# A change to a kernel

A Trainium2 kernel in raw Bass. Each change is traced through the code before it is run; then its result is given, and at the end why.

## The kernel

This version passes the check below. Parts that the changes do not touch are left out, as marked.

~~~python
from contextlib import ExitStack
import numpy as np
import concourse.bass as bass
from concourse import mybir
ALU = mybir.AluOpType
ACT = mybir.ActivationFunctionType
AX = mybir.AxisListType.X
F32 = mybir.dt.float32
F32R = mybir.dt.float32r
F16 = mybir.dt.float16
BF16 = mybir.dt.bfloat16
# ... lines 12 to 17 stand in the diff
    H0, _, KS = conv_w.shape
    D0 = E // H0
    H1, D1 = 8, E // 8
    F = W_fc.shape[0]
    NX, _, HID = W1.shape
    T = S // P
    C = E // P
    FC = F // P
    HC = HID // P
    G = 2
    TG = T // G
    N = S // G
    TILES = H0 * T
    NK = H0 - 1
    NMOD = 6 * E
# ... lines 33 to 39 stand in the diff
    NBK = (TOP * B * S + NX * (BLK - 1)) // BLK
    TRASH = NX * REGION
    ROWS = TRASH + (NBK - TOP * B * S // BLK + 1) * BLK
# ... lines 43 to 48 stand in the diff
            return ctx.enter_context(nc.sbuf_tensor(name, shape, dt))
        def sem(name):
            return ctx.enter_context(nc.semaphore(name))
        ident = sb("ident", [P, P])
# ... lines 53 to 55 left out
        eps_ln = sb("eps_ln", [P, 1])
        WqT0 = sb("WqT0", [P, C, E])
        WkT0 = sb("WkT0", [P, C, E])
        WvT0 = sb("WvT0", [P, C, E])
        WoT0 = sb("WoT0", [P, C, E])
# ... lines 61 to 76 left out
        X = sb("X", [P, T, E])
        MOD = sb("MOD", [P, 2, 6, E])
        Hn = sb("Hn", [P, T, E])
        hT = sb("hT", [P, C, S])
# ... lines 81 to 85 left out
        stats = sb("stats", [P, T, 6])
        mv = sb("mv", [P, T, 2])
        std = sb("std", [P, T])
        rstd = sb("rstd", [P, T])
# ... lines 90 to 96 stand in the diff
        pool_tick = sb("pool_tick", [P, T])
# ... lines 98 to 101 left out
        before = sb("before", [P, P], BF16)
        every = sb("every", [P, P], BF16)
        chosen = sb("chosen", [P, T, NX], BF16)
        place = sb("place", [P, TOP * T], U32)
        place_all = sb("place_all", [P, B, TOP * T])
        weight_all = sb("weight_all", [P, B, TOP * T])
        region = sb("region", [P, NX])
        free_row = sb("free_row", [P, NX])
# ... lines 110 to 116 stand in the diff
            if len(shape) == 1:
                return flat
            if len(shape) == 2:
                return flat.rearrange("p (a b) -> p a b", b=shape[1])
# ... lines 121 to 127 stand in the diff
        stage_mod = [at(26 + 12 * l, C, NMOD) for l in range(2)]
        QT = at(0, C, S)
# ... lines 130 to 134 left out
        A = at(32, T, E)
# ... lines 136 to 138 left out
        Kt_hi = [at(16 + 8 * i, C, S, space=split) for i in range(2)]
        Kt_lo = [at(32 + 8 * i, C, S, space=split) for i in range(2)]
        Kt = [Hn[:, :, :].rearrange("p (c a) e -> p c (a e)", c=C), hT[:, :, :]]
# ... lines 142 to 153 stand in the diff
        kT = [hT[:, 1, i * E:(i + 1) * E].rearrange("p (c n) -> p c n", c=C) for i in range(3)]
        qexps = [at(40 + 4 * i, C, 4, P) for i in range(2)]
# ... lines 156 to 159 left out
        H3 = at(16, T, E)
# ... lines 161 to 192 left out
        bank = [ctx.enter_context(nc.psum_tensor(f"bank{i}", [P, 512], F32)) for i in range(4)]
        score_a = ctx.enter_context(nc.psum_tensor("score_a", [P, 1024], F32))
        score_b = ctx.enter_context(nc.psum_tensor("score_b", [P, 1024], F32))
        scores = [score_a, score_b]
        wide = [score_a[:, 0:512], score_a[:, 512:1024], score_b[:, 0:512], score_b[:, 512:1024]]
# ... lines 198 to 207 left out
        s_modcp = sem("s_modcp")
# ... lines 209 to 215 stand in the diff
        s_std = sem("s_std")
        s_h = sem("s_h")
        s_hT_ps = sem("s_hT_ps")
        s_hT = sem("s_hT")
# ... lines 220 to 224 left out
        s_k0 = sem("s_k0")
# ... lines 226 to 237 left out
        s_att = sem("s_att")
        s_at_ps = sem("s_at_ps")
        s_at = sem("s_at")
# ... lines 241 to 243 left out
        s_fc = sem("s_fc")
# ... lines 245 to 251 stand in the diff
        s_neg = sem("s_neg")
# ... lines 253 to 258 left out
        s_zero = sem("s_zero")
# ... lines 260 to 305 left out
        for i, (_, dst, slot) in enumerate(square_weights):
            blocks = [stage_sq[i][:, oc, ic * P:(ic + 1) * P] for ic in range(C) for oc in range(C)]
            wt_banks.append((blocks, dst[:, :, :] if slot is None else dst[:, :, slot * E:(slot + 1) * E]))
        for ic in range(C):
            for half in range(2):
                blocks = [stage_fc[:, 4 * half + k, ic * P:(ic + 1) * P] for k in range(4)]
                wt_banks.append((blocks, WfcT[:, ic:ic + 1, half * 512:(half + 1) * 512]))
        for pair in range(FC // 2):
            blocks = [stage_proj[:, oc, f * P:(f + 1) * P] for f in (2 * pair, 2 * pair + 1) for oc in range(C)]
# ... lines 315 to 320 stand in the diff
        def _(sp):
            for i, (w, _, _) in enumerate(square_weights):
                sp.dma_start(stage_sq[i], w.rearrange("(o p) i -> p o i", p=P)).then_inc(s_load, 16)
            sp.dma_start(stage_fc, W_fc.rearrange("(o p) i -> p o i", p=P)).then_inc(s_load, 16)
            sp.dma_start(stage_proj, W_proj.rearrange("(o p) i -> p o i", p=P)).then_inc(s_load, 16)
            sp.dma_start(Wg_sb[:, :, :], Wg.rearrange("(c p) x -> p c x", p=P)).then_inc(s_load, 16)
# ... lines 327 to 356 stand in the diff
                    sp.wait_ge(s_w12_lo, 2 * k - 2)
                for i, w in enumerate((W1, W2)):
                    sp.dma_start(W12s[s][:, C * i:C * i + C, :],
                                 w[e].rearrange("(c p) h -> p c h", p=P)).then_inc(s_w12[s], 16)
                return e
            def block_rows(k, s, wait):
                row = sp.value_load(table[0:1, 1, bass.ds(k, 1)], min_val=0, max_val=ROWS - BLK)
# ... lines 364 to 381 left out
            sp.wait_ge(s_modrow, 1)
            for l in range(2):
# ... lines 384 to 402 stand in the diff
            fetch_block(1, 1, False, False)
            for b in range(B - 1):
                sp.dma_start(XF[b], res_dram[b]).then_inc(s_fin_in, 16)
            for b in range(B):
                sp.dma_start(gb_rows[:, b, :],
                             mod_rows_dram[1, b, 5 * E:6 * E].partition_broadcast(P)).then_inc(s_fin_in, 16)
# ... lines 409 to 423 left out
        def _(pool):
# ... lines 425 to 445 left out
            def tick(m):
                return nc.gpsimd.tensor_tensor(pool_tick[:, m:m + 1], ident[:, 0:1], ident[:, 0:1], ALU.mult)
            def convolve_keys(b, h, i):
                for c in range(C):
                    pool.wait_ge(s_ktap, b * (NK * C) + (h - 1) * C + c + 1)
                    tick(0)
                    for t in (1, 2):
                        nc.gpsimd.tensor_scalar(tap, K_raw[:, c, t:t + S], filt_h[i][:, c, t:t + 1], None, ALU.mult)
                        nc.gpsimd.drain()
                        last = nc.gpsimd.tensor_tensor(Kt[i][:, c, :], Kt[i][:, c, :], tap, ALU.add)
                        if t == 2:
                            last.then_inc(s_kt, 1)
                        nc.gpsimd.drain()
# ... lines 459 to 463 left out
            def split_v(b, h, i):
# ... lines 465 to 471 left out
                nc.gpsimd.tensor_tensor(part[2], V_rest, part[1], ALU.subtract).then_inc(s_vhead, 1)
            def prepare_head(b, h, i, ahead):
                split_keys(b, h + 1, 1 - i)
                pool.wait_ge(s_pv, b * TILES + h * T + 1)
                tick(1)
                split_v(b, h + 1, 1 - i)
# ... lines 478 to 497 stand in the diff
                nc.gpsimd.drain()
# ... lines 499 to 541 left out
        def _(pe):
            mm = nc.tensor.matmul
# ... lines 544 to 562 left out
            for i, (blocks, _) in enumerate(wt_banks):
                if i >= 4:
                    pe.wait_ge(s_wt_sb, i - 3)
                for k, blk in enumerate(blocks):
# ... lines 567 to 589 stand in the diff
                    else:
# ... lines 591 to 625 left out
            def attention_head(b, h, i, last_head):
                for qt in range(T):
                    transpose_probs(b, h, qt)
                    if qt + 2 < T:
# ... lines 630 to 635 stand in the diff
                if j < T:
                    if ready is not None:
                        pe.wait_ge(ready, need)
                    if j >= 2:
                        pe.wait_ge(s_at, n + j - 1)
                    for c in range(C):
                        last = nc.tensor.transpose(bank[j % 2][:, c * P:(c + 1) * P], src[:, c * P:(c + 1) * P],
                                                   ident[:, :])
                    last.then_inc(s_at_ps, 1)
            def project_out_mm(b, layer, j, srcT, WoT):
# ... lines 646 to 652 left out
                    last.then_inc(s_op, 1)
# ... lines 654 to 660 stand in the diff
                        pe.wait_ge(s_relu, b * (G * FC) + n - 3)
# ... lines 662 to 664 left out
                    last.then_inc(s_fc, 1)
# ... lines 666 to 672 stand in the diff
                            last = mm(bank[2 + i][:, k * E:(k + 1) * E], hid[:, f, j * P:(j + 1) * P],
# ... lines 674 to 680 stand in the diff
                        pe.wait_ge(s_p1sb, b * T + j - 1)
# ... lines 682 to 726 left out
            def three(dst, w_hi, w_lo, x_hi, x_lo, start, stop):
                mm(dst, w_hi, x_hi, start=start, stop=False)
# ... lines 729 to 735 stand in the diff
                                  start=(c == 0), stop=(c == C - 1))
                last.then_inc(s_logit, 1)
                pe.wait_ge(s_onehot, b + 1)
                mm(bank[3][:, 0:T * NX], before[:, :], chosen[:, :, :].rearrange("p t x -> p (t x)"),
                   start=True, stop=False)
                for j in range(T - 1):
                    mm(bank[3][:, (j + 1) * NX:T * NX].rearrange("p (t x) -> p t x", x=NX), every[:, :],
                       chosen[:, j:j + 1, :].to_broadcast([P, T - 1 - j, NX]), start=False, stop=(j == T - 2))
                for j in range(T):
                    last = mm(bank[3][:, T * NX:(T + 1) * NX], every[:, :], chosen[:, j, :],
                              start=(j == 0), stop=(j == T - 1))
                last.then_inc(s_rank, 1)
            def block_rows(k, s, seen, reused):
                pe.wait_ge(s_xr[s], seen)
# ... lines 750 to 792 left out
            def experts():
# ... lines 794 to 798 left out
                with pe.Fori(1, (NBK - 3) // 2) as pair:
                    for s in range(2):
# ... lines 801 to 809 stand in the diff
                score_tile(b, 0, 0, 0)
                score_tile(b, 0, 0, 1)
                with pe.Fori(0, H0 // 2 - 1) as pair:
                    for i in range(2):
# ... lines 814 to 822 stand in the diff
                    transpose_norm(b, 1, g)
# ... lines 824 to 850 left out
        def _(act):
            def copy(dst, src):
                return nc.scalar.activation(dst, src, ACT.Copy)
# ... lines 854 to 868 left out
            for l in range(2):
                for n in range(3):
                    act.wait_ge(s_modps, 3 * l + n + 1)
                    copy(mod_rows[:, l, n * 512:(n + 1) * 512], wide[n + 1][0:B, :]).then_inc(s_modcp, 1)
            for i, (_, dst) in enumerate(wt_banks):
                act.wait_ge(s_wt_ps, i + 1)
# ... lines 875 to 881 stand in the diff
                roots(b, k, g)
# ... lines 883 to 890 stand in the diff
                copy(filt_h[i][:, :, :], filt[:, :, bass.ds(h, 1), :].rearrange("p c h t -> p c (h t)"))
            def first_tap(h, i, c):
                nc.scalar.activation(Kt[i][:, c, :], K_raw[:, c, 0:S], ACT.Copy,
                                     scale=filt[:, c, bass.ds(h, 1), 0]).then_inc(s_ktap, 1)
            def exponentials(b, h, qt):
                act.wait_ge(s_max, b * TILES + h * T + qt + 1)
                nc.scalar.activation(SC[qt % 2], scores[qt % 2][:, :], ACT.Exp,
                                     bias=exp_bias[:, qt % 2:qt % 2 + 1]).then_inc(s_exp, 1)
# ... lines 899 to 904 stand in the diff
                                             bank[half][:, :], ACT.Copy, scale=PSCALE).then_inc(s_pt_hi, 1)
                    if qt + 1 < T:
# ... lines 907 to 912 stand in the diff
                        if qt < C:
                            first_tap(h + 2, i, qt)
                    if not last_head and 3 <= qt < 3 + C:
                        act.wait_ge(s_kt, b * (NK * C) + h * C + (qt - 3) + 1)
                        keys_hi(b, h + 1, 1 - i, qt - 3)
            def project_out(b, layer, j, srcT):
                n = b * 2 * T + layer * T
                act.wait_ge(s_at_ps, n + j + 1)
                if j >= 2:
                    act.wait_ge((s_op_even, s_op)[j % 2], b * T + layer * (T // 2) + j // 2)
                copy(srcT[j % 2].rearrange("p a b -> p (a b)"), bank[j % 2][:, 0:E]).then_inc(s_at, 1)
            def ffn(b, g):
                for f in range(FC + 1):
                    n = g * FC + f
                    if f < FC:
                        act.wait_ge(s_fc, b * (G * FC) + n + 1)
                        if n >= 2:
                            act.wait_ge(s_hid, b * (G * FC) + n - 1)
                        nc.scalar.activation(relu[n % 2], wide[n % 4], ACT.Relu).then_inc(s_relu, 1)
                    if f > 0:
                        act.wait_ge(s_relu, b * (G * FC) + n)
                        if g == 1 and f == 1:
                            act.wait_ge(s_y, b * 4 + 2)
# ... lines 936 to 944 stand in the diff
                    if k < TG:
                        act.wait_ge(s_p1, b * T + j + 1)
                        copy(T1[:, j, :], scores[j % 2][:, :]).then_inc(s_p1sb, 1)
# ... lines 948 to 1015 left out
            def weigh_first(n):
                act.wait_ge(s_yg[n % RING], 16 * TOP * (n // RING + 1))
                if n >= 2:
# ... lines 1019 to 1029 stand in the diff
                    else:
                        dst, bias = QT[:, oc, g * N:(g + 1) * N], bq_col
                    nc.scalar.activation(dst, wide[u % 4], ACT.Identity, bias=bias[:, oc:oc + 1]).then_inc(s_qk_act, 1)
                nc.scalar.drain()
                for c in range(C):
                    copy(Q_hi[:, c, :], QT[:, c, :]).then_inc(s_q_hi, 1)
                for c in range(C):
                    act.wait_ge(s_k0, b * C + c + 1)
                    keys_hi(b, 0, 0, c)
                filter_head(1, 1)
                nc.scalar.drain()
# ... lines 1041 to 1053 stand in the diff
                    roots(b, 1, g)
# ... lines 1055 to 1082 left out
        def _(dve):
# ... lines 1084 to 1117 left out
            def row(l, m, n):
# ... lines 1119 to 1131 stand in the diff
                V_.drain()
                for j in range(g * TG, (g + 1) * TG):
                    last = V_.bn_aggr(mv[:, j, :], stats[:, j, :])
                last.then_inc(s_var, 1)
                V_.drain()
# ... lines 1137 to 1149 stand in the diff
                    V_.tensor_scalar(Kt[0][:, c, :], K_raw[:, c, 0:S], filt[:, c, 0, 0:1], None, ALU.mult)
# ... lines 1151 to 1158 left out
            def largest(b, h, qt, after=None):
# ... lines 1160 to 1165 left out
                    dve.wait_ge(s_pv, after)
# ... lines 1167 to 1175 stand in the diff
                        last = V_.scalar_tensor_tensor(out=PT_lo[:, ks, :].rearrange("p a b -> p (a b)"),
                                                       in0=bank[half][:, :], scalar=PSCALE,
                                                       in1=PT_hi[:, ks, :].rearrange("p a b -> p (a b)"),
                                                       op0=ALU.mult, op1=ALU.subtract)
                    last.then_inc(s_pt_lo, 1)
                    if qt + 2 < T:
                        largest(b, h, qt + 2, after=t + 1)
                    elif not last_head:
# ... lines 1184 to 1190 stand in the diff
                    V_.reciprocal(row_inv[:, qt, bass.ds(h, 1)], pv[:, 0:1])
                    if last_head:
                        V_.drain()
# ... lines 1194 to 1199 stand in the diff
                    dve.wait_ge(s_op, b * T + layer * (T // 2) + i + 1)
                    V_.tensor_tensor(buf, bank[2 + i % 2][:, :].rearrange("p (k e) -> p k e", k=2),
                                     bias[:, :].unsqueeze(1).to_broadcast([P, 2, E]), ALU.add).then_inc(s_op_used, 1)
                    V_.drain()
                    V_.tensor_tensor(buf, buf, row(layer, 2, 2), ALU.mult)
                    V_.drain()
                    V_.tensor_tensor(X[:, js, :], X[:, js, :], buf, ALU.add)
                    V_.drain()
                    if i % 2 == 1:
# ... lines 1209 to 1225 stand in the diff
            def activate1(b, g):
# ... lines 1227 to 1233 left out
                for k in range(TG):
                    j = g * TG + k
                    V_.scalar_tensor_tensor(out=T1[:, j, 0:2 * E], in0=T1[:, j, 0:2 * E], scalar=0.0, in1=EX[:, k, :],
                                            op0=ALU.max, op1=ALU.add).then_inc(s_elu, 1)
                V_.drain()
# ... lines 1239 to 1245 stand in the diff
                    r = slice(32 * h, 32 * h + 32)
                    last = V_.tensor_copy(qexps[j % 2][r, :, h, :], wide[j % 2][r, 0:E].rearrange("p (c n) -> p c n", c=C))
# ... lines 1248 to 1282 left out
            def router(b):
                L, eq, one1, L2, one2, cmb = gate
# ... lines 1285 to 1317 left out
                V_.tensor_tensor(weight_all[:, bass.ds(b, 1), T:2 * T].rearrange("p a t -> p (a t)"), top[:, 3, :],
                                 top[:, 6, :], ALU.mult)
                V_.reciprocal(weight_all[:, bass.ds(b, 1), 0:T].rearrange("p a t -> p (a t)"), top[:, 5, :])
                dve.wait_ge(s_rank, b + 1)
                V_.tensor_tensor(L, bank[3][:, 0:T * NX].rearrange("p (t x) -> p t x", x=NX),
                                 free_row[:, :].unsqueeze(1).to_broadcast([P, T, NX]), ALU.add)
                V_.drain()
                V_.tensor_tensor(free_row[:, :], free_row[:, :], bank[3][:, T * NX:(T + 1) * NX], ALU.add)
                V_.tensor_tensor(eq, L, one1, ALU.mult)
                V_.tensor_tensor(cmb, L, one2, ALU.mult)
                V_.drain()
                for k, rows in enumerate((eq, cmb)):
# ... lines 1330 to 1421 left out
            def combine(n):
# ... lines 1423 to 1425 left out
                V_.scalar_tensor_tensor(out=y, in0=y, scalar=weight_all[:, b, T + j:T + j + 1], in1=weighed[n % 2],
                                        op0=ALU.mult, op1=ALU.add)
                V_.drain()
# ... lines 1429 to 1437 stand in the diff
                V_.drain()
# ... lines 1439 to 1443 left out
                for c in range(C):
                    dve.wait_ge(s_kt_hi, b * (H0 * C) + c + 1)
                    V_.tensor_tensor(Kt_lo[0][:, c, :], Kt[0][:, c, :], Kt_hi[0][:, c, :].bitcast(F32),
                                     ALU.subtract).then_inc(s_kt_lo, 1)
                for u in range(8, 12):
                    j = 2 * (u - 8)
# ... lines 1450 to 1461 stand in the diff
                    norm(b, 2, g)
                for g in range(G):
# ... lines 1464 to 1485 left out
def kernel(**inputs):
# ... lines 1487 to 1492 left out
    for name in _INS:
        a = _np.ascontiguousarray(inputs[name])
        arrays[f"in_{name}_dram"] = a
        args.append(nc.dram_tensor(f"in_{name}_dram", a.shape, _mybir.dt.from_np(a.dtype), kind="ExternalInput").ap())
    for i, (shape, dtype) in enumerate(_OUTS):
        dt = _mybir.dt.from_np(_np.dtype(dtype))
        args.append(nc.dram_tensor(f"out_{i}_dram", shape, dt, kind="ExternalOutput").ap())
# ... lines 1500 to 1503 left out
~~~

## The check

Each version is built for the chip and then run in the instruction-level simulator with its race detector on. The run must end, and the outputs must be finite and agree with the reference within bounds. A version can fail by a data race, a semaphore race, a deadlock, NaN or inf, wrong values, a read of memory that it has not written, or a refusal by the build. The simulator fills memory that was never written with NaN and refuses most reads of bytes that still belong to an earlier tile.

## Change 1, to the kernel above

~~~diff
--- before.py
+++ after.py
@@ -12,6 +12,25 @@
 U32 = mybir.dt.uint32
 I32 = mybir.dt.int32
 P = 128
+def spike_levels(steps, beta, threshold):
+    def spikes(y):
+        mem, n = np.float32(0), 0
+        for _ in range(steps):
+            reset = np.float32(mem - threshold > 0)
+            mem = np.float32(np.float32(np.float32(beta * mem) + y) - np.float32(reset * threshold))
+            n += int(mem - threshold > 0)
+        return n
+    levels = []
+    for k in range(1, steps + 1):
+        lo, hi = (int(np.array([v], np.float32).view(np.int32)[0]) for v in (0.0, 2.0 * float(threshold)))
+        while hi - lo > 1:
+            mid = (lo + hi) // 2
+            if spikes(np.array([mid], np.int32).view(np.float32)[0]) < k:
+                lo = mid
+            else:
+                hi = mid
+        levels.append(float(np.array([lo], np.int32).view(np.float32)[0]))
+    return levels
 def adaln_two_layer_kernel(nc, query, Wq0, bq0, Wk0, bk0, Wv0, bv0, Wo0, bo0, conv_w, conv_b, W_fc, W_proj, c0, wmod0,
                            Wq1, bq1, Wk1, bk1, Wv1, bv1, Wu1, bu1, Wo1, bo1, scale1, Wg, W1, W2, W3, c1, wmod1, out):
     B, S, E = query.shape
@@ -33,7 +52,8 @@
     VP = 3
     VW = 1 + VP * D0
     PSCALE = float(2 ** 15)
-    NLN = 4
+    NLN = 3
+    STEPS, BETA, THRESHOLD = 5, np.float32(0.9), np.float32(1.0)
     TOP = 2
     BLK = 2 * P
     REGION = B * S + BLK
@@ -43,6 +63,7 @@
     mod_rows_dram = nc.dram_tensor("mod_rows_scratch", (2, B, NMOD), F32, kind="Internal").ap()
     routed_dram = nc.dram_tensor("routed_rows_scratch", (ROWS, E), F32, kind="Internal").ap()
     expert_dram = nc.dram_tensor("expert_rows_scratch", (NBK * BLK, E), F32, kind="Internal").ap()
+    heads_dram = nc.dram_tensor("heads_scratch", (B, S, E), F32, kind="Internal").ap()
     resid_dram = nc.dram_tensor("residual_scratch", (B, S, E), F32, kind="Internal").ap()
     with ExitStack() as ctx:
         def sb(name, shape, dt=F32):
@@ -90,7 +111,6 @@
         V_head = [sb(f"V_head{i}", [P, T, VW], BF16) for i in range(2)]
         exp_bias = sb("exp_bias", [P, 2])
         row_inv = sb("row_inv", [P, T, H0])
-        x_next1 = sb("x_next1", [P, 2, 2 * E])
         KV = [sb(f"KV{i}", [P, C, P]) for i in range(2)]
         kv_new = sb("kv_new", [P, C, P])
         V_rest = kv_new[:, 0, :].rearrange("p (t d) -> p t d", d=D0)
@@ -110,7 +130,9 @@
         count = sb("count", [P, NBK])
         KB = 256
         work = sb("work", [P, 52 * KB + 16])
-        split = sb("split", [P, 64 * KB], F32R)
+        with nc.sbuf_tensor("split", [P, 64 * KB], F32R) as split:
+            pass
+        arena = sb("arena", [P, 64 * KB])
         def at(kib, *shape, space=work):
             n = int(np.prod(shape))
             flat = space[:, int(kib * KB):int(kib * KB) + n]
@@ -121,7 +143,10 @@
             if len(shape) == 3:
                 return flat.rearrange("p (a b c) -> p a b c", b=shape[1], c=shape[2])
             raise ValueError(shape)
-        X_next = [at(48 + 1 / 16, 2, 2 * E), x_next1[:, :, :]]
+        MODA = MOD[:, :, :, :].rearrange("p l m e -> p (l m) e")[:, 0:2 * (B + 1), :].rearrange(
+            "p (b m) e -> p b m e", m=2)
+        h0 = at(0, T, E)
+        levels = spike_levels(STEPS, BETA, THRESHOLD)
         stage_sq = [at(2 * i, C, E) for i in range(9)]
         stage_fc = at(18, FC, E)
         stage_proj = hT[:, :, :]
@@ -142,12 +167,10 @@
         AT = [at(28 + i, C, P) for i in range(2)]
         prod = at(30, 2, E)
         hid = at(0, FC, N)
-        neg = at(16, TG, E)
-        Y = at(20, TG, E)
-        leak = at(24, TG, E)
         cnt = at(28, TG * E // 2).bitcast(BF16).rearrange("p (t e) -> p t e", e=E)
         relu = [at(32 + 2 * i, N) for i in range(2)]
         gained = at(36, TG, E)
+        AL = at(0, T, E, space=arena)
         T1 = at(0, T, 4 * E)
         EX = at(32, TG, 2 * E)
         qT = [hT[:, 0, i * E:(i + 1) * E].rearrange("p (c n) -> p c n", c=C) for i in range(3)]
@@ -209,7 +232,15 @@
         s_modrow = sem("s_modrow")
         s_modst = sem("s_modst")
         s_const = sem("s_const")
-        s_next = sem("s_next")
+        s_moda = sem("s_moda")
+        s_md = sem("s_md")
+        s_al = sem("s_al")
+        s_afree = sem("s_afree")
+        s_var0 = sem("s_var0")
+        s_std0 = sem("s_std0")
+        s_h0 = sem("s_h0")
+        s_hT0_ps = sem("s_hT0_ps")
+        s_hT0 = sem("s_hT0")
         s_x = sem("s_x")
         s_out = sem("s_out")
         s_var = sem("s_var")
@@ -245,7 +276,7 @@
         s_relu = sem("s_relu")
         s_hid = sem("s_hid")
         s_y = sem("s_y")
-        s_ysb = sem("s_ysb")
+        s_spk = sem("s_spk")
         s_p1 = sem("s_p1")
         s_p1sb = sem("s_p1sb")
         s_t1 = sem("s_t1")
@@ -315,6 +346,7 @@
             wt_banks.append((blocks, WprojT[:, 2 * pair:2 * pair + 2, :]))
         x_dram = query.rearrange("b (t p) e -> b p t e", p=P)
         out_dram = out.rearrange("b (t p) e -> b p t e", p=P)
+        a_dram = heads_dram.rearrange("b (t p) e -> b p t e", p=P)
         res_dram = resid_dram.rearrange("b (t p) e -> b p t e", p=P)
         block = ctx.enter_context(nc.Block())
         @block.sync
@@ -327,30 +359,32 @@
             def load_batch(b, g):
                 tiles = slice(g * TG, (g + 1) * TG)
                 sp.dma_start(X[:, tiles, :], x_dram[b, :, tiles, :]).then_inc(s_x, 16)
-            def load_mod(b, l, landed):
+            def load_mod(b, l):
                 sp.dma_start(MOD[:, l, :, :].rearrange("p m e -> p (m e)"),
-                             mod_rows_dram[l, b, :].partition_broadcast(P)).then_inc(landed, 16)
-            def load_next(b):
+                             mod_rows_dram[l, b, :].partition_broadcast(P)).then_inc(s_md, 16)
+            def attention_batch(b):
+                sp.wait_ge(s_h0, 2 * (b + 1))
                 for g in range(G):
-                    for a in range(2):
-                        first = g * TG + 2 * a
-                        sp.dma_start(X_next[g][:, a, :].rearrange("p (k e) -> p k e", k=2),
-                                     x_dram[b, :, first:first + 2, :]).then_inc(s_next, 16)
-            def batch(b, last_batch):
-                if not last_batch:
-                    sp.wait_ge(s_h, b * (NLN * G) + 2)
-                    load_next(b + 1)
-                    sp.wait_ge(s_h, b * (NLN * G) + 6)
-                    load_mod(b + 1, 0, s_next)
+                    load_batch((b + 1) % B, g)
+                sp.wait_ge(s_att, (b + 1) * T)
+                sp.dma_start(a_dram[b], A[:, :, :]).then_inc(s_afree, 16)
+            def load_heads(b):
+                sp.dma_start(AL, a_dram[b]).then_inc(s_al, 16)
+            def batch(b):
+                if b < B - 1:
+                    sp.wait_ge(s_at, b * 2 * T + T)
+                    load_heads(b + 1)
+                    sp.wait_ge(s_h, b * (NLN * G) + 4)
+                    load_mod(b + 1, 0)
                     for g in range(G):
                         tiles = slice(g * TG, (g + 1) * TG)
-                        sp.wait_ge(s_h, b * (NLN * G) + 7 + g)
+                        sp.wait_ge(s_h, b * (NLN * G) + 5 + g)
                         sp.dma_start(res_dram[b, :, tiles, :], X[:, tiles, :]).then_inc(s_xres, 16)
+                    load_mod(b + 1, 1)
                     sp.wait_ge(s_xres, (b + 1) * G * 16)
                     sp.wait_ge(s_scat, (b + 1) * TOP * T * 16)
                     for g in range(G):
                         load_batch(b + 1, g)
-                    load_mod(b + 1, 1, s_x)
             def block_weights(k, s, wait):
                 e = sp.value_load(table[0:1, 0, bass.ds(k, 1)], min_val=0, max_val=NX - 1)
                 if wait:
@@ -384,19 +418,25 @@
                 sp.dma_start(mod_rows_dram[l], mod_rows[:, l, :]).then_inc(s_modst, 16)
             sp.wait_ge(s_modst, 32)
             sp.wait_ge(s_wt_sb, len(wt_banks))
-            load_next(0)
-            load_mod(0, 0, s_next)
             for g in range(G):
                 load_batch(0, g)
-            load_mod(0, 1, s_x)
+            for b in range(B + 1):
+                sp.dma_start(MODA[:, b, :, :].rearrange("p m e -> p (m e)"),
+                             mod_rows_dram[0, b % B, 0:2 * E].partition_broadcast(P)).then_inc(s_moda, 16)
             sp.wait_ge(s_ident, 1)
             for x in range(NX + 1):
                 first, rows = x * REGION, REGION if x < NX else ROWS - TRASH
                 sp.dma_start(routed_dram[first:first + rows, :].rearrange("(p k) e -> p k e", p=P),
                              blank.unsqueeze(1).to_broadcast([P, rows // P, E])).then_inc(s_blank, 16)
-            with sp.Fori(0, B - 1) as b:
-                batch(b, False)
-            batch(B - 1, True)
+            for b in range(B):
+                attention_batch(b)
+            sp.wait_ge(s_h0, 2 * (B + 1))
+            for l in range(2):
+                load_mod(0, l)
+            sp.wait_ge(s_afree, 16 * (B + 1))
+            load_heads(0)
+            for b in range(B):
+                batch(b)
             sp.wait_ge(s_scat, B * TOP * T * 16)
             sp.wait_ge(s_table1, 1)
             fetch_block(0, 0, False, False)
@@ -478,20 +518,20 @@
                 if ahead:
                     convolve_keys(b, h + 2, i)
             with pool.Fori(0, B) as b:
-                pool.wait_ge(s_k0, (b + 1) * C)
-                convolve_keys(b, 1, 1)
                 pool.wait_ge(s_v, b * 4 + 4)
                 tick(1)
                 split_v(b, 0, 0)
+                convolve_keys(b, 1, 1)
                 with pool.Fori(0, H0 // 2 - 1) as pair:
                     for i in range(2):
                         prepare_head(b, pair * 2 + i, i, True)
                 prepare_head(b, H0 - 2, 0, False)
-                nc.gpsimd.drain()
-                for i in range(2):
-                    last = nc.gpsimd.memset(qexps[i], 0.0)
-                nc.gpsimd.drain()
-                tick(3).then_inc(s_zero, 1)
+            nc.gpsimd.drain()
+            for i in range(2):
+                nc.gpsimd.memset(qexps[i], 0.0)
+            nc.gpsimd.drain()
+            tick(3).then_inc(s_zero, 1)
+            with pool.Fori(0, B) as b:
                 for j in range(T):
                     pool.wait_ge(s_p1sb, b * T + j + 1)
                     nc.gpsimd.tensor_tensor(T1[:, j, :], T1[:, j, :], bqkvu_row[:, :], ALU.add).then_inc(s_t1, 1)
@@ -567,23 +607,32 @@
                     last = nc.tensor.transpose(bank[i % 4][:, k * P:(k + 1) * P], blk, ident[:, :])
                 last.then_inc(s_wt_ps, 1)
             def transpose_norm(b, k, g):
+                n = b * (NLN * G) + (k - 1) * G
                 for c in range(C):
-                    pe.wait_ge(s_h, b * (NLN * G) + k * G + g + 1)
+                    pe.wait_ge(s_h, n + g + 1)
                     if g == 1:
-                        pe.wait_ge(s_hT, b * (NLN * G * C) + (k * G) * C + c + 1)
+                        pe.wait_ge(s_hT, n * C + c + 1)
                     for j in range(TG):
-                        src = (Hn, Hn, Hn, H3)[k]
+                        src = (Hn, Hn, H3)[k - 1]
                         last = nc.tensor.transpose(bank[c][:, j * P:(j + 1) * P],
                                                    src[:, g * TG + j, c * P:(c + 1) * P], ident[:, :])
                     last.then_inc(s_hT_ps, 1)
+            def transpose_first(seen, g):
+                pe.wait_ge(s_h0, seen + g + 1)
+                for c in range(C):
+                    for j in range(TG):
+                        last = nc.tensor.transpose(wide[2 * g + c][:, j * P:(j + 1) * P],
+                                                   h0[:, g * TG + j, c * P:(c + 1) * P], ident[:, :])
+                    last.then_inc(s_hT0_ps, 1)
             def project_qkv(b):
-                pe.wait_ge(s_hT, b * 16 + 4)
                 for u in range(12):
-                    if u >= 4:
+                    if u < 4:
+                        pe.wait_ge(s_hT0, b * 4 + 2 + 2 * (u // 2))
+                    else:
                         pe.wait_ge(s_qk_act, b * 8 + u - 3)
                     dst = wide[u % 4]
                     if u < 8:
-                        w, oc, g = (WkT0, WqT0)[u // 4], (u % 4) // 2, u % 2
+                        w, oc, g = (WkT0, WqT0)[u // 4], u % 2, (u % 4) // 2
                         for c in range(C):
                             last = mm(dst, w[:, c, oc * P:(oc + 1) * P], hT[:, c, g * N:(g + 1) * N],
                                       start=(c == 0), stop=(c == C - 1))
@@ -630,6 +679,8 @@
                         score_tile(b, h, i, qt + 2)
                     elif not last_head:
                         score_tile(b, h + 1, 1 - i, qt + 2 - T)
+                    else:
+                        transpose_first(b * G + G, qt + 2 - T)
                     times_v(b, h, i, qt)
             def project_out(b, layer, j, src, srcT, WoT, ready, need):
                 n = b * 2 * T + layer * T
@@ -654,7 +705,7 @@
                 else:
                     last.then_inc(s_op_even, 1)
             def ffn(b, g):
-                pe.wait_ge(s_hT, b * 16 + 4 + 2 * g + 2)
+                pe.wait_ge(s_hT, b * 12 + 2 * g + 2)
                 for f in range(FC):
                     n = g * FC + f
                     if n >= 4:
@@ -666,7 +717,7 @@
                 pe.wait_ge(s_hid, b * (G * FC) + (g + 1) * FC)
                 for i in range(2):
                     if g == 1:
-                        pe.wait_ge(s_ysb, b * 4 + i + 1)
+                        pe.wait_ge(s_spk, b * 4 + i + 1)
                     for k in range(2):
                         j = 2 * i + k
                         for f in range(FC):
@@ -674,7 +725,7 @@
                                       WprojT[:, f, :], start=(f == 0), stop=(f == FC - 1))
                     last.then_inc(s_y, 1)
             def project1(b, g):
-                pe.wait_ge(s_hT, b * 16 + 8 + 2 * g + 2)
+                pe.wait_ge(s_hT, b * 12 + 4 + 2 * g + 2)
                 for k in range(TG):
                     j = g * TG + k
                     if j >= 2:
@@ -729,7 +780,7 @@
                 mm(dst, w_hi, x_lo, start=False, stop=False)
                 return mm(dst, w_lo, x_hi, start=False, stop=stop)
             def route(b):
-                pe.wait_ge(s_hT, b * 16 + 16)
+                pe.wait_ge(s_hT, b * 12 + 12)
                 for j in range(T):
                     for c in range(C):
                         last = mm(bank[2][:, j * NX:(j + 1) * NX], hT[:, c, j * P:(j + 1) * P], Wg_sb[:, c, :],
@@ -801,9 +852,9 @@
                         expert_block(pair * 2 + s, s, pair * 16 + 16 * (s + 1), 2, False)
                 for k in range(NBK - 3, NBK):
                     expert_block(k, k % 2, 16 * ((k + 1) // 2 + 1), 2, k == NBK - 1)
+            for g in range(G):
+                transpose_first(0, g)
             with pe.Fori(0, B) as b:
-                for g in range(G):
-                    transpose_norm(b, 0, g)
                 project_qkv(b)
                 pe.wait_ge(s_q_lo, (b + 1) * C)
                 pe.wait_ge(s_v, b * 4 + 4)
@@ -814,9 +865,10 @@
                         attention_head(b, pair * 2 + i, i, False)
                 attention_head(b, H0 - 2, 0, False)
                 attention_head(b, H0 - 1, 1, True)
+            with pe.Fori(0, B) as b:
                 for j in range(T + 1):
                     if j < T:
-                        project_out(b, 0, j, A[:, j, :], AT, WoT0, s_att, (b + 1) * T)
+                        project_out(b, 0, j, AL[:, j, :], AT, WoT0, s_al, b * 16 + 16)
                     if j > 0:
                         project_out_mm(b, 0, j - 1, AT, WoT0)
                 for g in range(G):
@@ -875,7 +927,7 @@
                 copy(dst, bank[i % 4][:, :].rearrange("p (a b) -> p a b", a=dst.shape[1])).then_inc(s_wt_sb, 1)
             act.wait_ge(s_table, 16 * NTABLE)
             def roots(b, k, g):
-                act.wait_ge(s_var, b * (NLN * G) + k * G + g + 1)
+                act.wait_ge(s_var, b * (NLN * G) + (k - 1) * G + g + 1)
                 nc.scalar.activation(std[:, g * TG:(g + 1) * TG], mv[:, g * TG:(g + 1) * TG, 1], ACT.Sqrt,
                                      bias=eps_ln[:, 0:1]).then_inc(s_std, 1)
             def norm(b, k, g):
@@ -883,8 +935,15 @@
                 features_out(b, k, g)
             def features_out(b, k, g):
                 for c in range(C):
-                    act.wait_ge(s_hT_ps, b * (NLN * G * C) + (k * G + g) * C + c + 1)
+                    act.wait_ge(s_hT_ps, b * (NLN * G * C) + ((k - 1) * G + g) * C + c + 1)
                     copy(hT[:, c, g * N:(g + 1) * N], bank[c][:, :]).then_inc(s_hT, 1)
+            def first_roots(seen):
+                act.wait_ge(s_var0, seen)
+                nc.scalar.activation(std[:, :], mv[:, :, 1], ACT.Sqrt, bias=eps_ln[:, 0:1]).then_inc(s_std0, 1)
+            def first_features(seen, g):
+                for c in range(C):
+                    act.wait_ge(s_hT0_ps, seen + g * C + c + 1)
+                    copy(hT[:, c, g * N:(g + 1) * N], wide[2 * g + c]).then_inc(s_hT0, 1)
             def keys_hi(b, h, i, c):
                 copy(Kt_hi[i][:, c, :], Kt[i][:, c, :]).then_inc(s_kt_hi, 1)
             def filter_head(h, i):
@@ -899,6 +958,8 @@
             def attention_head(b, h, i, ahead, last_head):
                 for qt in range(T):
                     t = b * TILES + h * T + qt
+                    if last_head and qt == T - 1:
+                        first_features(b * (G * C) + G * C, 0)
                     for half in range(2):
                         act.wait_ge(s_tr, t * 2 + half + 1)
                         nc.scalar.activation(PT_hi[:, 4 * half:4 * half + 4, :].rearrange("p a b -> p (a b)"),
@@ -907,6 +968,10 @@
                         exponentials(b, h, qt + 1)
                     elif not last_head:
                         exponentials(b, h + 1, 0)
+                    else:
+                        first_features(b * (G * C) + G * C, 1)
+                    if last_head and qt == 0:
+                        first_roots(b + 2)
                     if ahead:
                         if qt == 0:
                             filter_head(h + 2, i)
@@ -936,9 +1001,6 @@
                         nc.scalar.activation(hid[:, f - 1, :], relu[(n - 1) % 2], ACT.Square).then_inc(s_hid, 1)
                 if g == 1:
                     roots(b, 2, 0)
-                for i in range(2):
-                    act.wait_ge(s_y, b * 4 + g * 2 + i + 1)
-                    copy(Y[:, 2 * i:2 * i + 2, :].rearrange("p a b -> p (a b)"), bank[2 + i][:, :]).then_inc(s_ysb, 1)
             def activate1(b, g):
                 for k in range(TG + 1):
                     j = g * TG + k
@@ -1019,11 +1081,12 @@
                     act.wait_ge(s_fin, n - 1)
                 nc.scalar.activation(weighed[n % 2], Yg[:, TOP * (n % RING), :], ACT.Copy,
                                      scale=weight_all[:, n // T, n % T:n % T + 1]).then_inc(s_half, 1)
+            first_roots(1)
+            for g in range(G):
+                first_features(0, g)
             with act.Fori(0, B) as b:
-                for g in range(G):
-                    norm(b, 0, g)
                 for u in range(8):
-                    oc, g = (u % 4) // 2, u % 2
+                    oc, g = u % 2, (u % 4) // 2
                     act.wait_ge(s_qkv_ps, b * 12 + u + 1)
                     if u < 4:
                         dst, bias = K_raw[:, oc, 1 + g * N:1 + (g + 1) * N], bk_col
@@ -1041,13 +1104,13 @@
                 act.wait_ge(s_qkv_ps, b * 12 + 12)
                 for c in range(C):
                     first_tap(1, 1, c)
-                act.wait_ge(s_x, b * 48 + 48)
                 exponentials(b, 0, 0)
                 with act.Fori(0, H0 // 2 - 1) as pair:
                     for i in range(2):
                         attention_head(b, pair * 2 + i, i, True, False)
                 attention_head(b, H0 - 2, 0, False, False)
                 attention_head(b, H0 - 1, 1, False, True)
+            with act.Fori(0, B) as b:
                 for j in range(T):
                     project_out(b, 0, j, AT)
                 for g in range(G):
@@ -1119,13 +1182,9 @@
                 return MOD[:, l, m:m + 1, :].to_broadcast([P, n, E])
             def norm(b, k, g):
                 l, m = k // 2, 3 * (k % 2)
-                dst = H3 if k == NLN - 1 else Hn
+                dst = H3 if k == NLN else Hn
                 js = slice(g * TG, (g + 1) * TG)
-                if k == 0:
-                    dve.wait_ge(s_next, b * 80 + 80)
                 def x(j):
-                    if k == 0:
-                        return X_next[g][:, j % TG // 2, (j % 2) * E:(j % 2 + 1) * E]
                     return X[:, j, :]
                 for j in range(g * TG, (g + 1) * TG):
                     V_.bn_stats(stats[:, j, :], x(j))
@@ -1137,13 +1196,40 @@
                 for j in range(g * TG, (g + 1) * TG):
                     V_.scalar_tensor_tensor(out=Hn[:, j, :], in0=x(j), scalar=mv[:, j, 0:1],
                                             in1=MOD[:, l, m + 1, :], op0=ALU.subtract, op1=ALU.mult)
-                dve.wait_ge(s_std, b * (NLN * G) + k * G + g + 1)
+                dve.wait_ge(s_std, b * (NLN * G) + (k - 1) * G + g + 1)
                 V_.reciprocal(rstd[:, js], std[:, js])
                 V_.drain()
                 for j in range(g * TG, (g + 1) * TG):
                     last = V_.scalar_tensor_tensor(out=dst[:, j, :], in0=Hn[:, j, :], scalar=rstd[:, j:j + 1],
                                                    in1=MOD[:, l, m, :], op0=ALU.mult, op1=ALU.add)
                 last.then_inc(s_h, 1)
+            def first_centre(b, j):
+                return V_.scalar_tensor_tensor(out=h0[:, j, :], in0=X[:, j, :], scalar=mv[:, j, 0:1],
+                                               in1=MODA[:, bass.ds(b, 1), 1, :].rearrange("p a e -> p (a e)"),
+                                               op0=ALU.subtract, op1=ALU.mult)
+            def first_scale(b, j):
+                return V_.scalar_tensor_tensor(out=h0[:, j, :], in0=h0[:, j, :], scalar=rstd[:, j:j + 1],
+                                               in1=MODA[:, bass.ds(b, 1), 0, :].rearrange("p a e -> p (a e)"),
+                                               op0=ALU.mult, op1=ALU.add)
+            def first_norm():
+                dve.wait_ge(s_x, 32)
+                dve.wait_ge(s_moda, 16 * (B + 1))
+                for j in range(T):
+                    V_.bn_stats(stats[:, j, :], X[:, j, :])
+                V_.drain()
+                for j in range(T):
+                    last = V_.bn_aggr(mv[:, j, :], stats[:, j, :])
+                last.then_inc(s_var0, 1)
+                V_.drain()
+                for j in range(T):
+                    first_centre(0, j)
+                dve.wait_ge(s_std0, 1)
+                V_.reciprocal(rstd[:, :], std[:, :]).then_inc(s_afree, 16)
+                V_.drain()
+                for j in range(T):
+                    last = first_scale(0, j)
+                    if j % TG == TG - 1:
+                        last.then_inc(s_h0, 1)
             def convolve_first_head(b):
                 dve.wait_ge(s_qk_act, b * 8 + 4)
                 for c in range(C):
@@ -1167,9 +1253,13 @@
                 V_.scalar_tensor_tensor(out=exp_bias[:, i:i + 1], in0=neg_max, scalar=convb_row[:, bass.ds(h, 1)],
                                         in1=convb_row[:, bass.ds(h, 1)], op0=ALU.subtract,
                                         op1=ALU.add).then_inc(s_max, 1)
-            def attention_head(b, h, last_head):
+            def attention_head(b, h, last_head, next_stats=False):
                 for qt in range(T):
                     t = b * TILES + h * T + qt
+                    if next_stats:
+                        if qt == 0:
+                            dve.wait_ge(s_x, b * 32 + 64)
+                        V_.bn_stats(stats[:, qt, :], X[:, qt, :])
                     for half in range(2):
                         dve.wait_ge(s_pt_hi, t * 2 + half + 1)
                         ks = slice(4 * half, 4 * half + 4)
@@ -1184,7 +1274,10 @@
                         largest(b, h + 1, qt + 2 - T, after=t + 1)
                     else:
                         dve.wait_ge(s_pv, t + 1)
-                        V_.memset(exp_bias[:, qt % 2:qt % 2 + 1], 0.0)
+                    if next_stats:
+                        last = V_.bn_aggr(mv[:, qt, :], stats[:, qt, :])
+                        if qt == T - 1:
+                            last.then_inc(s_var0, 1)
                     pv = bank[2 + qt % 2]
                     V_.reduce_sum(A[:, qt, bass.ds(h * D0, D0)],
                                   pv[:, 1:VW].rearrange("p (v d) -> p d v", v=VP), AX)
@@ -1194,6 +1287,18 @@
                         heads = A[:, qt, :].rearrange("p (h d) -> p h d", d=D0)
                         V_.tensor_tensor(heads, heads, row_inv[:, qt, :].unsqueeze(2).to_broadcast([P, H0, D0]),
                                          ALU.mult).then_inc(s_att, 1)
+                        if qt < 2:
+                            for j in range(TG * qt, TG * qt + TG):
+                                first_centre(b + 1, j)
+                        elif qt < 6:
+                            if qt == 2:
+                                dve.wait_ge(s_std0, b + 2)
+                                V_.reciprocal(rstd[:, :], std[:, :])
+                                V_.drain()
+                            for j in (2 * qt - 4, 2 * qt - 3):
+                                last = first_scale(b + 1, j)
+                            if qt % 2 == 1:
+                                last.then_inc(s_h0, 1)
             def project_out(b, layer, buf, bias):
                 for i in range(T // 2):
                     js = slice(2 * i, 2 * i + 2)
@@ -1209,17 +1314,19 @@
                         norm(b, 2 * layer + 1, i // 2)
             def spikes(b, g):
                 js = slice(g * TG, (g + 1) * TG)
-                dve.wait_ge(s_ysb, b * 4 + g * 2 + 2)
-                V_.tensor_scalar(cnt, Y, 1.0, None, ALU.is_gt)
-                for step in range(4):
-                    old, unit, fires = (Y, 1.0, ALU.is_gt) if step == 0 else (neg, -1.0, ALU.is_lt)
-                    V_.scalar_tensor_tensor(out=leak, in0=old, scalar=0.9 * unit, in1=Y, op0=ALU.mult, op1=ALU.add)
-                    V_.drain()
-                    V_.scalar_tensor_tensor(out=neg, in0=old, scalar=unit, in1=leak, op0=fires, op1=ALU.subtract)
-                    V_.drain()
-                    V_.scalar_tensor_tensor(out=cnt, in0=neg, scalar=-1.0, in1=cnt, op0=ALU.is_lt, op1=ALU.add)
-                V_.drain()
-                V_.scalar_tensor_tensor(out=gained, in0=cnt, scalar=0.2, in1=row(0, 5, TG), op0=ALU.mult, op1=ALU.mult)
+                for i in range(2):
+                    dve.wait_ge(s_y, b * 4 + g * 2 + i + 1)
+                    y = bank[2 + i][:, :]
+                    fired = cnt[:, 2 * i:2 * i + 2, :].rearrange("p t e -> p (t e)")
+                    V_.tensor_scalar(fired, y, levels[0], None, ALU.is_gt)
+                    for level in levels[1:]:
+                        V_.drain()
+                        last = V_.scalar_tensor_tensor(out=fired, in0=y, scalar=level, in1=fired,
+                                                       op0=ALU.is_gt, op1=ALU.add)
+                    last.then_inc(s_spk, 1)
+                V_.drain()
+                V_.scalar_tensor_tensor(out=gained, in0=cnt, scalar=1.0 / STEPS, in1=row(0, 5, TG),
+                                        op0=ALU.mult, op1=ALU.mult)
                 V_.drain()
                 V_.tensor_tensor(X[:, js, :], X[:, js, :], gained, ALU.add)
                 V_.drain()
@@ -1239,7 +1346,7 @@
             def spread(b, j):
                 dve.wait_ge(s_qkT, b * T + j + 1)
                 if j == 0:
-                    dve.wait_ge(s_zero, b + 1)
+                    dve.wait_ge(s_zero, 1)
                 if j >= 2:
                     dve.wait_ge(s_en, (b * T + j - 1) * C)
                 for h in range(4):
@@ -1429,9 +1536,8 @@
                 V_.tensor_tensor(y, y, gb_rows[:, b, :], ALU.mult)
                 V_.drain()
                 V_.tensor_tensor(XF[b][:, j, :], XF[b][:, j, :], y, ALU.add).then_inc(s_fin, 1)
+            first_norm()
             with dve.Fori(0, B) as b:
-                for g in range(G):
-                    norm(b, 0, g)
                 for i in range(C):
                     for edge in (0, S + 1):
                         V_.memset(K_raw[:, i, edge:edge + 1], 0.0)
@@ -1450,12 +1556,16 @@
                     dve.wait_ge(s_qkv_ps, b * 12 + u + 1)
                     V_.tensor_tensor(V[:, j:j + 2, :], wide[u % 4].rearrange("p (k e) -> p k e", k=2),
                                      bv_row[:, :].unsqueeze(1).to_broadcast([P, 2, E]), ALU.add).then_inc(s_v, 1)
+                dve.wait_ge(s_afree, b * 16 + 16)
                 largest(b, 0, 0)
                 largest(b, 0, 1)
-                with dve.Fori(0, H0 - 1) as h:
+                with dve.Fori(0, H0 - 2) as h:
                     attention_head(b, h, False)
+                attention_head(b, H0 - 2, False, True)
                 attention_head(b, H0 - 1, True)
-                dve.wait_ge(s_x, b * 48 + 48)
+            with dve.Fori(0, B) as b:
+                dve.wait_ge(s_x, b * 32 + 32 * (B + 1))
+                dve.wait_ge(s_md, b * 32 + 32)
                 project_out(b, 0, prod, bo0_row)
                 for g in range(G):
                     spikes(b, g)
~~~

### Trace

**Step 1. Hunks in order.**
- `spike_levels` is host code. `NLN` goes 4→3. `heads_dram` is new, `x_next1` is dropped.
- `split` is allocated and released, and `arena` follows at equal size. New views: `MODA` (over `MOD`), `h0` (work 0), `AL` (arena 0). `neg`, `Y` and `leak` go.
- New semaphores: `s_moda, s_md, s_al, s_afree, s_var0, s_std0, s_h0, s_hT0_ps, s_hT0, s_spk`. `s_next` and `s_ysb` go.
- SP: `attention_batch`, `load_heads`, a new `batch`, and loops split into two phases.
- Pool: `convolve_keys` moves after the `s_v` wait; `qexps` is zeroed once.
- PE: `transpose_first`, a new `project_qkv` order, `s_hT` bases of 12, and the loop split in two. `transpose_norm(b, 0, g)` is removed.
- ACT: `first_roots` and `first_features`; the Y copies go; loop split.
- DVE: `first_norm`, the next batch's norm inside the last heads, `spikes` reading PSUM; loop split.

**Step 2. Space and aliases.** With C=2 and T=8, E=256, S=1024, N=512. `arena` has the 64 KiB of the released `split`. `AL` covers its first 8 KiB; the lines placing the Q halves are left out. `load_heads(0)` waits `s_afree` 16(B+1), which requires the last batch's `s_att`, so every score matmul is finished. That closes the alias for `AL`. `h0` shares work 0–8 KiB with `QT`. ACT writes `QT` only after `first_features` has waited for all four `s_hT0_ps` increments, so the PE reads of `h0` are over. `MODA` uses 2(B+1) of 12 rows and fits for B up to 5; B is not printed.

**Step 3. `s_afree`.** The DVE reciprocal adds 16, and each A store adds 16. DVE waits b*16+16: at b=0 its own increment meets it, since no store starts before `s_att` reaches 8. At b=1 it needs 32, the increment plus store 0. Store 1 needs `s_att` 16, past that wait, so increments cannot substitute for one another. The Trainium skill's DMA page advises a dedicated semaphore that is 0 at first DMA use, and its overview gives compute semaphores steps of 1. This one is 16 at its first DMA. Whether the builder objects is not shown, so this stays a small risk.

**Step 4. X and MOD.** `s_x` is 32 after the start and 32(b+2) after `attention_batch(b)`. DVE waits b*32+64 and gets it. Reload b+1 follows `s_h0` 2(b+1), when X has been centred and scaled. Phase 2 waits b*32+32(B+1): at b=0 that is the initial load plus B reloads, the last of batch 0 through `% B`. At b=1, 32 more arrive. `s_md` is 32, then 64. `MOD[0]` is overwritten after `s_h` b*6+4, behind `spikes` of both groups. `MOD[1]` is overwritten after b*6+6, behind norm 3. Both close.

**Step 5. Early norm.** Could PE starve at the last head? At qt=6 it waits `s_h0` 2b+3, given by DVE at qt=3. At qt=7 it waits 2b+4, given at qt=5. DVE at qt=2 waits `s_std0` b+2, which ACT gives at qt=0 after `s_var0` b+2 from head H0-2. No cycle. `transpose_first` at qt=6 writes `score_a`, whose scores have been exponentiated before `transpose_probs(6)`. At qt=7 it writes `score_b` likewise. `project_qkv` u=0,1 waits `s_hT0` 4b+2, and u=2,3 waits 4b+4; these match the g=0 and g=1 copies.

**Step 6. hT as `Kt[1]`.** Could Pool overwrite hT while V is projected? `convolve_keys(b, 1, 1)` now follows `pool.wait_ge(s_v, b * 4 + 4)`, so the PE reads are finished. ACT's `first_tap(1, 1, c)` follows `s_qkv_ps` b*12+12. Closed.

**Step 7. Spikes.** `levels` takes the largest float with fewer than k spikes and compares with `is_gt`, giving the same count. Each `scalar_tensor_tensor` over `levels[1:]` has one PSUM input (`y`) and one SBUF input, which is legal. PE for g=1 waits `s_spk` b*4+i+1 before rewriting bank 2+i. Closed.

**Step 8. Removed waits on PE.** The old loop began each batch with `transpose_norm(b, 0, g)`, which waits `s_h` from a DVE norm issued after `router(b-1)`. What else did that order? `route(b)` ends with matmuls into `bank[3]` and `last.then_inc(s_rank, 1)`. DVE then does `dve.wait_ge(s_rank, b + 1)`, reads `bank[3][:, 0:T * NX]`, drains, and reads `bank[3][:, T * NX:(T + 1) * NX]` for `free_row`.

**Step 9. PE in batch b+1 of phase 2.** `project_out(b, 0, j, AL[:, j, :], ..., s_al, b * 16 + 16)` is first. For batch 1 it needs 32. `load_heads(1)` started at `s_at` 8, long before router 0, so it does not order anything with the router. PE transposes into banks 0 and 1. ACT copies them after `s_at_ps`, and for j>=2 after `s_op_even` or `s_op`, all from PE. `project_out_mm` j=0,1 writes bank 2. Its logits were read before `s_onehot`, which PE has passed. At j=2, i=1 it writes `bank[3]`, the bank DVE reads after `s_rank`.

**Step 10. Can a hidden wait close it?** The middle of `project_out_mm` is left out. `s_op_used` is raised only in DVE `project_out`. Every such increment of batch b precedes `router(b)`, and the next follows it, but in batch 1 that next one needs `s_op` of pair 0. A wait on it before pair 1 would serialise the two banks; none is printed. DVE's new `s_x` wait stops DVE, not PE. A wait in the unseen tail of PE's loop could close this; the printed lines show none. The PSUM page of the Trainium skill says a write and a read by two engines in one bank and quadrant collide, whatever the addresses. DVE's reads come soon after `s_rank`, so they may precede the write in time, but no printed edge orders them.

**Step 11. Once-only zeroing.** `qexps` is at work 40–48. Phase 2's printed views end at 40 (`EX`, `gained`), and `spread` writes the same diagonal blocks each batch, so the printed users keep the zeros.

**Step 12. Weighing.** Counters, reloads and early norms close. The open place is `bank[3]` between `router(b)` on DVE and `project_out_mm` pair 1 of batch b+1 on PE, one visible order of which was the removed `s_h` wait. The likeliest failure is a data race there. Unprinted lines leave room for a pass.

Verdict before the run: it fails with a data race (chance of passing: 42 in 100).

### Result

The version failed with a data race.

~~~text
PsumBankConflict: PSUM bank conflict (core 0): PE WRITE(bank3) and the earlier DVE READ(bank3) both use PSUM bank 3, partitions 0-31, and nothing orders them: the earlier instruction is DVE instruction #3697 and engine PE is only synchronized with DVE instructions through #3691.
Prior Instruction I-7051 : DVE TensorTensor out=[dt.float32@free_row_set:[[8, 128], [1, 8]]] in=[dt.float32@free_row_set:[[8, 128], [1, 8]], dt.float32@bank3_set+64:[[512, 128], [1, 8]]] op=AluOpType.add 
Current Instruction I-2697 :  PE Matmult wait:S[s_at]>=R[PE_tmp_2694] out=[dt.float32@bank3_set:[[512, 128], [1, 256]]] in=[dt.float32@WoT0_set:[[512, 128], [1, 256]], dt.float32@work_set+7168:[[13328, 128], [1, 128]]] start_tensor_calc=True stop_tensor_calc=False tile_size=(128, 128) tile_position=(0, 0) 
~~~

## Trying a fix

Steps 8 to 10 found it. DVE #3697 is the `free_row` add reading `bank3_set+64`; PE I-2697 starts `bank[3]` anew from `AT[0]` and `WoT0`, tile j=2, with PE synchronized only through DVE #3691. Missing is an edge from that read to PE; the end of `route` covers every later write.

~~~diff
--- before.py
+++ after.py
@@ -278,4 +278,5 @@
         s_y = sem("s_y")
         s_spk = sem("s_spk")
+        s_bank3_read = sem("s_bank3_read")
         s_p1 = sem("s_p1")
         s_p1sb = sem("s_p1sb")
@@ -797,4 +798,5 @@
                               start=(j == 0), stop=(j == T - 1))
                 last.then_inc(s_rank, 1)
+                pe.wait_ge(s_bank3_read, b + 1)
             def block_rows(k, s, seen, reused):
                 pe.wait_ge(s_xr[s], seen)
@@ -1430,5 +1432,6 @@
                                  free_row[:, :].unsqueeze(1).to_broadcast([P, T, NX]), ALU.add)
                 V_.drain()
-                V_.tensor_tensor(free_row[:, :], free_row[:, :], bank[3][:, T * NX:(T + 1) * NX], ALU.add)
+                V_.tensor_tensor(free_row[:, :], free_row[:, :], bank[3][:, T * NX:(T + 1) * NX],
+                                 ALU.add).then_inc(s_bank3_read, 1)
                 V_.tensor_tensor(eq, L, one1, ALU.mult)
                 V_.tensor_tensor(cmb, L, one2, ALU.mult)
~~~

The increment sits on the second and last printed `bank[3]` read, behind a drain after the first, so b+1 means both are done. DVE needs `s_rank` b+1, raised before PE's wait, so no cycle shows. The next increment needs the next `route`, after this wait, so the count does not race. One more semaphore is used. A left-out router buffer over the once-zeroed `qexps`, or another lost order in batch 1, could still fail. Chance of passing: 83 in 100.

The patched version passed the check.

The run confirms that the increment on the `free_row` read and the wait at the end of `route` order the pair, with no deadlock or count race; the patched version was not run on a chip. The patch cures the fault and keeps the change whole. It orders somewhat more than the reported pair: batch b+1's first transposes and the pair-0 projection, in banks 0 to 2, now also wait for the read. No other printed place needs mending.

## Why change 1 failed

The rule is on the PSUM page of the Trainium skill: two engines may not use one bank and quadrant unordered, whatever the addresses. In the passing kernel `transpose_norm(b, 0, g)` opened the batch and waited for `s_h` from a DVE norm issued after `router`; the change removed both. A chip would be exposed too: an overlap raises `PSUM_COLLISION` with wrong reads, and a late read would take projection values into `free_row`. How often a chip would show either was not measured.

The trace in hindsight. Steps 8 to 10 decided it, and they hold. Step 9's claim that the logits "were read before `s_onehot`" rests on left-out router lines, and step 10's absence of a closing wait rests on the left-out middle of `project_out_mm`. The first result settles the latter: no wait there orders the pair. Step 3's doubt about a compute increment of 16 on `s_afree` is settled for builder and simulator only, since the patched version keeps it and passes. Step 11's once-only zeroing of `qexps` also passed in the patched version.

To carry over. When a stage is removed from the head of a loop, list the waits it carried and check each PSUM bank or other shared buffer that another engine last reads or writes at the end of one iteration against its first conflicting use in the next; for a PSUM bank, any use by a second engine in the same quadrant counts.
